# A change to a kernel

A Trainium2 kernel in raw Bass. Each change is traced through the code before it is run; then its result is given, and at the end why.

## The inputs

The reference program's inputs, by name, type and shape:

~~~text
L0_attn_x: float32 [2, 1024, 128]
L0_attn_Wq: float32 [128, 128]
L0_attn_bq: float32 [128]
L0_attn_Wk: float32 [128, 128]
L0_attn_bk: float32 [128]
L0_attn_Wv: float32 [128, 128]
L0_attn_bv: float32 [128]
L0_attn_Wo: float32 [128, 128]
L0_attn_bo: float32 [128]
L0_ffn_Wr: float32 [8, 128]
L0_ffn_br: float32 [8]
L0_ffn_W1: float32 [8, 512, 128]
L0_ffn_b1: float32 [8, 512]
L0_ffn_W2: float32 [8, 128, 512]
L0_ffn_b2: float32 [8, 128]
L1_attn_Wq: float32 [128, 128]
L1_attn_bq: float32 [128]
L1_attn_Wk: float32 [128, 128]
L1_attn_bk: float32 [128]
L1_attn_Wv: float32 [128, 128]
L1_attn_bv: float32 [128]
L1_attn_Wo: float32 [128, 128]
L1_attn_bo: float32 [128]
L1_ffn_Wg: float32 [128, 8]
L1_ffn_W1: float32 [8, 128, 512]
L1_ffn_b1: float32 [8, 512]
L1_ffn_W2: float32 [8, 512, 128]
L1_ffn_b2: float32 [8, 128]
L1_ffn_Ws1: float32 [128, 512]
L1_ffn_bs1: float32 [512]
L1_ffn_Ws2: float32 [512, 128]
L1_ffn_bs2: float32 [128]
~~~

## The kernel

This version passes the check below. Parts that the changes do not touch are left out, as marked.

~~~python
import numpy as np
import concourse.bass as bass
from concourse import mybir
FP32 = mybir.dt.float32
BF16 = mybir.dt.bfloat16
ALU = mybir.AluOpType
ACT = mybir.ActivationFunctionType
AX = mybir.AxisListType
ENG = mybir.EngineType
P = 128
B, S, D = 2, 1024, 128
T = B * S
NT = T // P
TPB = S // P
BANK = 512
NC = T // BANK
CPB = NC // B
F, E = 512, 8
FJ = F // P
H, HD = 16, 8
NEG = 10000.0
EPS = 1e-5
TOPK_EPS = 1e-9
SHARED = 0.1
UNDERFLOW = 105.0
MAX_BLOCKS = 48
GROUP = BANK // P
SLOT = 16
QUADS = 4
MAX_AT, BIAS_AT = HD, HD + 1
GROUPS = [(half, parity) for half in range(2) for parity in range(2)]
NEAR = [2, 2, 3, 3]
NEAR_KEYS = max(NEAR) * P
V_HEAD = 16
V_TILE = H * V_HEAD + V_HEAD
N_EXPS = 3
N_SQUARES = 4
ROUTED_AHEAD = 4
ROUNDING = 1.02
def slope(h):
    return 1.0 / 2.0 ** (h / H)
def head_at(half, quad, parity):
    return 8 * half + 4 * parity + quad
def blocks_of(L):
    return (L + 1) * NT + E - 1
def groups_of(L):
    n = blocks_of(L)
    return [range(g, min(g + GROUP, n)) for g in range(0, n, GROUP)]
class Signal:
    def __init__(self, nc, name, step=1):
        self.sem = nc.alloc_semaphore(name)
        self.n = 0
        self.base = 0
        self.step = step
    def by(self, instruction):
        self.n += self.step
        instruction.then_inc(self.sem, self.step)
        return self.n
    def at(self, k):
        return self.base + k * self.step
class Arm:
    def __init__(self, general):
        self.general = general
        self.near = [TPB] * 4 if general else NEAR
        self.keys = S if general else NEAR_KEYS
        self.searched = TPB if general else 1
    def key_tiles(self, i):
        return TPB
    def search_steps(self, b):
        steps = []
        for c in range(b * CPB, (b + 1) * CPB):
            for t in range(4 * c, 4 * c + 4):
                steps += [("tile", t, piece) for piece in range(self.searched)]
                if t == 4 * c + 1 and c > b * CPB:
                    steps.append(("place", c - 1, 0))
        return steps + [("place", (b + 1) * CPB - 1, 0)]
    def steps(self, b):
        return [(4 * c + g, c, g, j, self.near[g])
                for c in range(b * CPB, (b + 1) * CPB) for g in range(4) for j in range(self.near[g])]
def build(nc, a, out):
    tensor, scalar, vector, gpsimd, sync = nc.tensor, nc.scalar, nc.vector, nc.gpsimd, nc.sync
    def sb(name, shape, dt=FP32):
        return nc.alloc_sbuf_tensor(name, shape, dt)
# ... lines 84 to 128 left out
    before = sb("before", [P, P], BF16)
# ... lines 130 to 141 left out
    routed_x = [nc.dram_tensor(f"routed_x{L}", [blocks_of(L) * P, D], FP32).ap() for L in range(2)]
    routed_y = [nc.dram_tensor(f"routed_y{L}", [blocks_of(L) * P, D], FP32).ap() for L in range(2)]
# ... lines 144 to 161 left out
    SHARE = 10496
    share = sb("share", [P, SHARE])
    def view(at, shape):
        n = int(np.prod(shape))
        assert at + n <= SHARE
        names = "abc"[:len(shape)]
        return share[:, at:at + n].rearrange(f"p ({' '.join(names)}) -> p {' '.join(names)}", **dict(zip(names, shape)))
# ... lines 169 to 176 left out
    kp_general = w2_all[:, :, :, :].rearrange("p e j d -> p (e j d)").rearrange("p (h q k) -> p h q k", h=2, q=2)
    va_general = w1_all[:, :, :].rearrange("p e f -> p (e f)")[:, 0:TPB * V_TILE].rearrange("p (t c) -> p t c", c=V_TILE)
    picked1 = attn
    head_out = xnT[:, :].rearrange("p (t d) -> p t d", d=D)
    l0_cols = sb("l0_cols", [P, 3, NT])
    neg_max, row_sum, inv_sum = (l0_cols[:, n, :] for n in range(3))
    recips = sb("recips", [P, 2, NT])
    psum = nc.alloc_psum_tensor("psum", [P, 8 * BANK], FP32)
    banks = [psum[:, n * BANK:(n + 1) * BANK] for n in range(8)]
    pairs = [psum[:, n * BANK:(n + 2) * BANK] for n in (2, 4, 0)]
    turned = psum[:, 6 * BANK:8 * BANK]
    def sig(name):
        return Signal(nc, name)
    def dma(name):
        return Signal(nc, name, 16)
    eps_made, ident_made, const_made, mask_made, zeros_made, counting_made, ones_made, pads_made = map(sig, (
        "eps_made", "ident_made", "const_made", "mask_made", "zeros_made", "counting_made", "ones_made", "pads_made"))
    x_in = [dma(f"x_in{c}") for c in range(NC)]
    ids_in, biases_in, guard_in, shared_in, stored_out = map(dma, ("ids_in", "biases_in", "guard_in", "shared_in", "stored_out"))
    weights_in = [dma(f"weights_in{L}") for L in range(2)]
    experts_in = [dma(f"experts_in{L}") for L in range(2)]
    zeroed = [dma(f"zeroed{L}") for L in range(2)]
    scattered = [dma(f"scattered{L}") for L in range(2)]
    rows_in = [dma(f"rows_in{i}") for i in range(2)]
    y_stored = [dma(f"y_stored{i}") for i in range(2)]
    picked = [dma(f"picked{i}") for i in range(6)]
    dve_step, act_step, pool_step = sig("dve_step"), sig("act_step"), sig("pool_step")
    moments, std_made, normed, flipped, xnT_made = map(sig, ("moments", "std_made", "normed", "flipped", "xnT_made"))
    bq0_ready, bq1_ready = sig("bq0_ready"), sig("bq1_ready")
    qk_multiplied, qk_made, v_multiplied, v_made = map(sig, ("qk_multiplied", "qk_made", "v_multiplied", "v_made"))
    scored, max_made, exped, probs_flipped, probsT_made, valued, y_made, attn_multiplied, attn_read, attn_made = map(sig, (
        "scored", "max_made", "exped", "probs_flipped", "probsT_made", "valued", "y_made", "attn_multiplied",
        "attn_read", "attn_made"))
    routed, logits_made, centred, exped_logits, counted, counts_read, placed, named = map(sig, (
        "routed", "logits_made", "centred", "exped_logits", "counted", "counts_read", "placed", "named"))
    rows_flipped, rowsT_made, w1_made, up_done, hidden_made, down_done, y_read = map(sig, (
        "rows_flipped", "rowsT_made", "w1_made", "up_done", "hidden_made", "down_done", "y_read"))
    tanh_made, combined, gated, x_made = map(sig, ("tanh_made", "combined", "gated", "x_made"))
    proj_done, proj_read = sig("proj_done"), sig("proj_read")
    squared, summed, norms_read, norms_flipped, flag_made = map(sig, (
        "squared", "summed", "norms_read", "norms_flipped", "flag_made"))
    v1_multiplied, v1_made = sig("v1_multiplied"), sig("v1_made")
    searched, found_read, rows_placed = map(sig, ("searched", "found_read", "rows_placed"))
    shared_up, shared_hidden, shared_down, shared_read = map(sig, ("shared_up", "shared_hidden", "shared_down", "shared_read"))
    s_done, p_made, pv_done, heads_read, merged_made, projected = map(sig, (
        "s_done", "p_made", "pv_done", "heads_read", "merged_made", "projected"))
    every = [eps_made, ident_made, const_made, mask_made, zeros_made, counting_made, ones_made, pads_made, ids_in, biases_in,
             guard_in, shared_in, stored_out, dve_step, act_step, pool_step, moments, std_made, normed, flipped,
             xnT_made, bq0_ready, bq1_ready, qk_multiplied, qk_made, v_multiplied, v_made, scored, max_made, exped,
             probs_flipped, probsT_made, valued, y_made, attn_multiplied, attn_read, attn_made, routed, logits_made,
             centred, exped_logits, counted, counts_read, placed, named, rows_flipped, rowsT_made, w1_made, up_done,
             hidden_made, down_done, y_read, tanh_made, gated, x_made, proj_done, proj_read, squared, summed,
             norms_read, norms_flipped, flag_made, v1_multiplied, v1_made, searched, found_read, rows_placed, combined,
             shared_up, shared_hidden, shared_down, shared_read, s_done, p_made, pv_done, heads_read, merged_made,
             projected]
    every += x_in + weights_in + experts_in + zeroed + scattered + rows_in + y_stored + picked
    N_WEIGHTS = [10, 15]
    def part(c):
        return slice(4 * c, 4 * c + 4)
    def cols(c):
        return slice(c * BANK, (c + 1) * BANK)
    def over_experts(col):
        return col[:, :].unsqueeze(2).to_broadcast([P, NT, E])
    def bias_of(L, i):
        return bvo[:, L, i, :].unsqueeze(1).to_broadcast([P, 4, D])
    blocks_before = [0, blocks_of(0)]
    groups_before = [0, len(groups_of(0))]
    loads_before = [[0, 0], [len(groups_of(0)[i::2]) for i in range(2)]]
    def projections(b):
        c0, c1 = b * CPB, b * CPB + 1
        return [("q", c0, 0), ("q", c0, 1), ("q", c1, 0), ("q", c1, 1), ("near", b, 0), ("near", b, 1), ("all", c1, 0), ("all", c0, 0)]
    def projections_general():
        return [("q", c, half) for c in range(NC) for half in range(2)]
    def keys_of(A, b):
        if A.general:
            return kp_general, va_general
        return kp[:, b, :, :, :], va[:, b * max(NEAR):(b + 1) * max(NEAR), :]
    def ring_bank(n):
        return banks[2 + n % 3]
    def pool_scatter(L):
        gpsimd.wait_ge(placed.sem, placed.at(1 + 2 * L))
        for k in range(L + 1):
            for t in range(NT):
                scattered[L].by(gpsimd.indirect_dma_start(
                    out=routed_x[L][:, :], out_offset=bass.IndirectOffsetOnAxis(ap=slots_u[k][:, t:t + 1], axis=0),
                    in_=xn[:, t, :], in_offset=None))
    def pool_gather(L, k, b, target, signal):
        for t in range(b * TPB, (b + 1) * TPB):
            signal.by(gpsimd.indirect_dma_start(
                out=target[:, t, :], out_offset=None, in_=routed_y[L][:, :],
                in_offset=bass.IndirectOffsetOnAxis(ap=slots_u[k][:, t:t + 1], axis=0)))
    def pool(A):
        eps_made.by(gpsimd.memset(eps[:, :], EPS))
        t = pool_step.by(gpsimd.memset(ident[:, :], 0.0))
        gpsimd.wait_ge(pool_step.sem, t)
        ident_made.by(gpsimd.affine_select(
            out=ident[:, :], in_=ident[:, :], compare_op=ALU.not_equal, fill=1.0, base=0,
            pattern=[[-1, P]], channel_multiplier=1))
        zeros_made.by(gpsimd.memset(zeros[:, :], 0.0))
        t = pool_step.by(gpsimd.memset(mask[:, :], 0.0))
        gpsimd.wait_ge(pool_step.sem, t)
        mask_made.by(gpsimd.affine_select(
            out=mask[:, :], in_=mask[:, :], compare_op=ALU.is_ge, fill=-NEG, base=0,
            pattern=[[-1, P]], channel_multiplier=1))
        ones_made.by(gpsimd.memset(ones_f[:, :], 1.0))
        ones_made.by(gpsimd.memset(ones_b[:, :], 1.0))
        t = pool_step.by(gpsimd.memset(before[:, :], 1.0))
        gpsimd.wait_ge(pool_step.sem, t)
        t = pool_step.by(gpsimd.affine_select(
            out=before[:, :], in_=before[:, :], compare_op=ALU.is_gt, fill=0.0, base=0,
            pattern=[[1, P]], channel_multiplier=-1))
        gpsimd.wait_ge(pool_step.sem, t)
        counting_made.by(gpsimd.tensor_scalar(before[:, :], before[:, :], -1.0, None, ALU.add))
        for e in range(E):
            const_made.by(gpsimd.memset(first_rank[:, e:e + 1], float(E - e)))
        counting_made.by(gpsimd.memset(by_expert[:, :, :], 0.0))
        pads_made.by(gpsimd.memset(max_rows[:, :, :, :], 0.0))
        if not A.general:
            t = pool_step.by(gpsimd.memset(va[:, :, :], 0.0))
            gpsimd.wait_ge(pool_step.sem, t)
            pads_made.by(gpsimd.memset(
                va[:, :, 0:H * V_HEAD].rearrange("p t (h c) -> p t h c", c=V_HEAD)[:, :, :, HD:HD + 1], 1.0))
        gpsimd.wait_ge(normed.sem, normed.at(NC))
        gpsimd.wait_ge(zeroed[0].sem, zeroed[0].at(len(groups_of(0))))
        pool_scatter(0)
        gpsimd.wait_ge(xnT_made.sem, xnT_made.at(NC))
        gpsimd.wait_ge(scattered[0].sem, scattered[0].at(NT))
        for i in range(2):
            gpsimd.wait_ge(y_stored[i].sem, y_stored[i].at(loads_before[1][i]))
        for b in range(B):
            pool_gather(0, 0, b, xn, picked[b])
        gpsimd.wait_ge(normed.sem, normed.at(2 * NC))
        gpsimd.wait_ge(zeroed[1].sem, zeroed[1].at(len(groups_of(1))))
        pool_scatter(1)
        if not A.general:
            gpsimd.wait_ge(flag_made.sem, flag_made.at(1))
        yield
        if A.general:
            t = pool_step.by(gpsimd.memset(va_general[:, :, :], 0.0))
            gpsimd.wait_ge(pool_step.sem, t)
            t = pads_made.by(gpsimd.memset(
                va_general[:, :, 0:H * V_HEAD].rearrange("p t (h c) -> p t h c", c=V_HEAD)[:, :, :, HD:HD + 1], 1.0))
            gpsimd.wait_ge(pads_made.sem, t)
        gpsimd.wait_ge(scattered[1].sem, scattered[1].at(2 * NT))
        for i in range(2):
            gpsimd.wait_ge(y_stored[i].sem, y_stored[i].at(loads_before[1][i] + len(groups_of(1)[i::2])))
        for b in range(B):
            for k in range(2):
                pool_gather(1, k, b, (picked1, xn)[k], picked[2 + 2 * b + k])
        if A.general:
            yield
            for _ in range(2 * B - 1):
                yield
    def sp_weights0():
        ld = weights_in[0]
        for i, name in enumerate(("Wq", "Wk", "Wv", "Wo")):
            ld.by(sync.dma_start(wqkvo0[:, i, :], a[f"L0_attn_{name}"]))
        for i, name in enumerate(("bv", "bo")):
            ld.by(sync.dma_start(bvo[:, 0, i, :], a[f"L0_attn_{name}"].partition_broadcast(P)))
        ld.by(sync.dma_start(router_w[:, 0, :], a["L0_router"]))
        ld.by(sync.dma_start(router_b[:, :], a["L0_ffn_br"].partition_broadcast(P)))
        ld.by(sync.dma_start(b1[:, 0, 0:E, :], a["L0_b1"]))
        ld.by(sync.dma_start(b2_rows[0], a["L0_b2"].partition_broadcast(P).rearrange("p (e d) -> p e d", d=D)))
    def sp_weights1():
        ld = weights_in[1]
        ld.by(sync.dma_start(wq1[:, :, :], a["L1_Wq_slots"]))
        ld.by(sync.dma_start(wk1[:, :, :], a["L1_Wk_slots"]))
# ... lines 344 to 349 left out
        ld.by(sync.dma_start(key_rhs[:, :], a["key_rhs"]))
        for i, name in enumerate(("bv", "bo")):
            ld.by(sync.dma_start(bvo[:, 1, i, :], a[f"L1_attn_{name}"].partition_broadcast(P)))
        ld.by(sync.dma_start(router_w[:, 1, :], a["L1_router"]))
        ld.by(sync.dma_start(b1[:, 1, :, :], a["L1_b1"]))
        ld.by(sync.dma_start(shared_b2[:, :], a["L1_ffn_bs2"].partition_broadcast(P)))
        ld.by(sync.dma_start(limits[:, :], a["limits"]))
    def sp_experts(L):
        experts_in[L].by(sync.dma_start(w1_all[:, :, :], a[f"L{L}_W1"].rearrange("e d f -> d e f")))
        experts_in[L].by(sync.dma_start(w2_all[:, :, :, :].rearrange("p e j d -> p (e j) d"),
                                        a[f"L{L}_W2"].rearrange("e (j p) d -> p (e j) d", p=P)))
    def sp_zero(L):
        for group in groups_of(L):
            m = len(group)
            zeroed[L].by(sync.dma_start(
                routed_x[L][group[0] * P:(group[0] + m) * P, :].rearrange("(k p) d -> p k d", p=P),
                zeros[:, :].unsqueeze(1).to_broadcast([P, m, D])))
    def sp_routed(L):
        groups = groups_of(L)
        g0 = groups_before[L]
        def load_rows(g):
            if g0 + g >= 2:
                sync.wait_ge(rows_flipped.sem, rows_flipped.at(g0 + g - 1 if g >= 2 else g0))
            b0, m = groups[g][0], len(groups[g])
            rows_in[g % 2].by(sync.dma_start(
                rows[:, g % 2, 0:m, :], routed_x[L][b0 * P:(b0 + m) * P, :].rearrange("(k p) d -> p k d", p=P)))
        sync.wait_ge(scattered[L].sem, scattered[L].at(NT * (L + 1)))
        load_rows(0)
        load_rows(1)
        for g in range(len(groups)):
            if g + 2 < len(groups):
                load_rows(g + 2)
            b0, m = groups[g][0], len(groups[g])
            sync.wait_ge(y_read.sem, y_read.at(blocks_before[L] + groups[g][-1] + 1))
            y_stored[g % 2].by(sync.dma_start(
                routed_y[L][b0 * P:(b0 + m) * P, :].rearrange("(k p) d -> p k d", p=P), y_rows[:, g % 2, 0:m, :]))
    def sp(A):
        ids_in.by(sync.dma_start(ids[:, :, :], a["ids"]))
        x_dram = a["L0_attn_x"].rearrange("b (t p) d -> p (b t) d", p=P)
        for c in range(NC):
            x_in[c].by(sync.dma_start(x[:, part(c), :], x_dram[:, part(c), :]))
            if c == 0:
                for i, name in enumerate(("bq", "bk")):
                    biases_in.by(sync.dma_start(bqk0[:, i:i + 1], a[f"L0_attn_{name}"].rearrange("(p o) -> p o", o=1)))
        sp_weights0()
        sp_experts(0)
        sync.wait_ge(zeros_made.sem, zeros_made.at(1))
# ... lines 397 to 418 left out
    def pe_flip_xn(c, bank):
        for k in range(4):
            last = tensor.transpose(bank[:, k * P:(k + 1) * P], xn[:, 4 * c + k, :], ident[:, :])
        flipped.by(last)
    def pe_logits(L, c, bank):
        for t in range(4 * c, 4 * c + 4):
            last = tensor.matmul(bank[:, t * E:(t + 1) * E], xnT[:, t * P:(t + 1) * P], router_w[:, L, :],
                                 start=True, stop=True)
        routed.by(last)
    def pe_counts(L, bank):
        n = E * NT
        flat = chosen[:, :, :].rearrange("p e t -> p (e t)")
        tensor.wait_ge(counting_made.sem, counting_made.at(2))
        tensor.wait_ge(ones_made.sem, ones_made.at(2))
        tensor.wait_ge(centred.sem, centred.at(L + 1))
        tensor.matmul(bank[:, 0:n], before[:, :], flat, start=True, stop=True)
        counted.by(tensor.matmul(bank[:, n:2 * n], ones_b[:, :], flat, start=True, stop=True))
    def pe_routed(L):
# ... lines 437 to 439 left out
        def flip_rows(g):
            tensor.wait_ge(rows_in[g % 2].sem, rows_in[g % 2].at(loads_before[L][g % 2] + g // 2 + 1))
            if g >= 2:
                tensor.wait_ge(rowsT_made.sem, rowsT_made.at(g0 + g - 1))
            for k in range(len(groups[g])):
                last = tensor.transpose(banks[g % 2][:, k * P:(k + 1) * P], rows[:, g % 2, k, :], ident[:, :])
            rows_flipped.by(last)
        def up(b):
            g, k = divmod(b, GROUP)
            value[b] = nc.values_load(block_expert[L][0:1, b:b + 1], engines=[ENG.PE], min_val=0, max_val=E - 1)
            if k == 0:
                tensor.wait_ge(rowsT_made.sem, rowsT_made.at(g0 + g + 1))
            if b >= 2:
                tensor.wait_ge(hidden_made.sem, hidden_made.at(b0 + b - 1))
            tensor.wait_ge(w1_made.sem, w1_made.at(b0 + b + 1))
            for j in range(FJ):
                last = tensor.matmul(banks[2 + b % 2][:, j * P:(j + 1) * P], w1_block[:, b % 2, j * P:(j + 1) * P],
                                     rowsT[:, g % 2, k * P:(k + 1) * P], start=True, stop=True)
            up_done.by(last)
        def down(b):
            if b >= 4:
                tensor.wait_ge(y_read.sem, y_read.at(b0 + b - 3))
            tensor.wait_ge(hidden_made.sem, hidden_made.at(b0 + b + 1))
            for j in range(FJ):
                last = tensor.matmul(banks[4 + b % 4][:, 0:D], hidden[:, b % 3, j, :],
                                     w2_all[:, bass.ds(value[b], 1), j, :].rearrange("p o d -> p (o d)"),
                                     start=(j == 0), stop=(j == FJ - 1))
            down_done.by(last)
        tensor.wait_ge(named.sem, named.at(L + 1))
        tensor.wait_ge(experts_in[L].sem, experts_in[L].at(2))
        flip_rows(0)
        up(0)
# ... lines 472 to 478 left out
    def pe_l0_attention(A, b, beside):
        first = b * TPB
        def score(t):
            if t >= first + 2:
                tensor.wait_ge(exped.sem, exped.at(t - 1))
            w = A.key_tiles(t - first) * P
            for at in range(0, w, BANK):
                m = min(BANK, w - at)
                last = tensor.matmul(pairs[t % 2][:, at:at + m], qT[:, t * P:(t + 1) * P],
                                     kT[:, b * S + at:b * S + at + m], start=True, stop=True)
            scored.by(last)
        def flip_probs(t):
            if t > first:
                tensor.wait_ge(probsT_made.sem, probsT_made.at(t))
            tensor.wait_ge(exped.sem, exped.at(t + 1))
            for j in range(A.key_tiles(t - first)):
                last = tensor.transpose(turned[:, j * P:(j + 1) * P], probs[:, t % 2, j * P:(j + 1) * P], ident[:, :])
            probs_flipped.by(last)
        def value(t):
            n = A.key_tiles(t - first)
            if t > first:
                tensor.wait_ge(y_made.sem, y_made.at(t))
            tensor.wait_ge(probsT_made.sem, probsT_made.at(t + 1))
            for j in range(n):
                last = tensor.matmul(banks[0][:, 0:P], v[:, b * TPB + j, :], probsT[:, t % 2, j * P:(j + 1) * P],
                                     start=(j == 0), stop=(j == n - 1))
            valued.by(last)
        def project(t):
            if t > first:
                tensor.wait_ge(attn_read.sem, attn_read.at(t))
            tensor.wait_ge(y_made.sem, y_made.at(t + 1))
            attn_multiplied.by(tensor.matmul(banks[1][:, 0:D], yT[:, t % 2, :], wqkvo0[:, 3, :], start=True, stop=True))
        score(first)
        score(first + 1)
        for t in range(first, first + TPB):
            flip_probs(t)
            if t + 2 < first + TPB:
                score(t + 2)
            for step in beside.get(t - first, ()):
# ... lines 518 to 521 left out
    def pe_l0_last(b):
        t = (b + 1) * TPB - 1
        tensor.wait_ge(attn_read.sem, attn_read.at(t))
        tensor.wait_ge(y_made.sem, y_made.at(t + 1))
        attn_multiplied.by(tensor.matmul(banks[1][:, 0:D], yT[:, t % 2, :], wqkvo0[:, 3, :], start=True, stop=True))
    def pe_projections(A, jobs, n0, b):
# ... lines 528 to 543 left out
        def window(c):
            return slice(48 - 16 * c, 48 - 16 * c + 64)
        for k, (kind, c, half) in enumerate(jobs):
            n = n0 + k
            bank = ring_bank(n)
# ... lines 549 to 568 left out
    def sums_behind(b, k):
        return 6 * b + max(0, min(4, k - 1))
    def piece_of(A, b, piece):
        if A.general:
            return piece * BANK, BANK
        return S - NEAR_KEYS, NEAR_KEYS
    def pe_near(A, bank, b, half, k0, w):
        tensor.matmul(bank[:, 0:w], wk1[:, half, :], xnT[:, b * S + k0:b * S + k0 + w], start=True, stop=False)
        proj_done.by(tensor.matmul(bank[:, 0:w], key_lhs[:, half, :], key_rhs[:, k0:k0 + w], start=False, stop=True))
    def pe_values1(t0, n, bank):
        for k in range(n):
            last = tensor.matmul(bank[:, k * D:(k + 1) * D], xnT[:, (t0 + k) * P:(t0 + k + 1) * P], wv1[:, :],
                                 start=True, stop=True)
        v1_multiplied.by(last)
    def pe_search(A, b, step, taken):
        kind, at, piece = step
# ... lines 585 to 599 left out
        keys, _ = keys_of(A, b)
# ... lines 601 to 610 left out
    def pe_shared_up(n):
        c, j = divmod(n, FJ)
        if n > 0:
            tensor.wait_ge(shared_hidden.sem, shared_hidden.at(n))
        shared_up.by(tensor.matmul(banks[6], shared_w1[:, j * P:(j + 1) * P], xnT[:, cols(c)], start=True, stop=True))
    def pe_shared_down(n):
        c, k = divmod(n, 4)
        if k == 0:
            if c > 0:
                tensor.wait_ge(shared_read.sem, shared_read.at(c))
            tensor.wait_ge(shared_hidden.sem, shared_hidden.at(FJ * c + FJ))
        for j in range(FJ):
            last = tensor.matmul(banks[7][:, k * D:(k + 1) * D], hT[:, c % 2, j, k * P:(k + 1) * P], shared_w2[:, j, :],
                                 start=(j == 0), stop=(j == FJ - 1))
        if k == 3:
            shared_down.by(last)
# ... lines 627 to 647 left out
    def pe_heads(A, batches):
# ... lines 649 to 651 left out
        def take():
            n = ring[0]
            ring[0] += 1
            if n >= 2:
                tensor.wait_ge(heads_read.sem, heads_read.at(n - 1))
            return banks[6 + n % 2]
# ... lines 658 to 671 left out
        def project(c):
            bank = take()
            tensor.wait_ge(merged_made.sem, merged_made.at(c + 1))
            for k in range(4):
                last = tensor.matmul(bank[:, k * D:(k + 1) * D], mergedT[:, c % 2, k * P:(k + 1) * P], wo1[:, :],
                                     start=True, stop=True)
            projected.by(last)
# ... lines 679 to 696 left out
        scores(s0, steps[0])
        for s, step in enumerate(steps):
            if s + 1 < len(steps):
                scores(s0 + s + 1, steps[s + 1])
            multiply(s0 + s, step)
        project((batches[-1] + 1) * CPB - 1)
    def steps_before(A, b):
        return b * len(A.steps(0))
    def search_taken(A, b):
        return b * sum(2 if s[0] == "tile" else 1 for s in A.search_steps(0))
    def pe(A):
        tensor.wait_ge(ident_made.sem, ident_made.at(1))
# ... lines 709 to 721 left out
        for c in range(NC):
# ... lines 723 to 726 left out
            if c == 1:
                tensor.wait_ge(weights_in[0].sem, weights_in[0].at(N_WEIGHTS[0]))
            if c > 0:
                project0(c - 1)
# ... lines 731 to 738 left out
        def free_of_counts():
            tensor.wait_ge(logits_made.sem, logits_made.at(1))
            tensor.wait_ge(counts_read.sem, counts_read.at(1))
        pe_l0_attention(A, 0, {0: [free_of_counts]})
        pe_l0_last(0)
        tensor.wait_ge(attn_read.sem, attn_read.at(TPB))
        tensor.wait_ge(probsT_made.sem, probsT_made.at(TPB))
        pe_routed(0)
        tensor.wait_ge(hidden_made.sem, hidden_made.at(blocks_of(0)))
        tensor.wait_ge(y_read.sem, y_read.at(blocks_of(0)))
        def flips(*chunks):
            for c in chunks:
                tensor.wait_ge(normed.sem, normed.at(NC + c + 1))
                pe_flip_xn(c, banks[2 + c])
        pe_l0_attention(A, 1, {TPB - 1: [lambda: flips(0, 1)]})
        tensor.wait_ge(weights_in[1].sem, weights_in[1].at(N_WEIGHTS[1]))
        tensor.wait_ge(guard_in.sem, guard_in.at(1))
        tensor.wait_ge(probsT_made.sem, probsT_made.at(NT))
# ... lines 757 to 778 left out
        for _ in jobs:
# ... lines 780 to 782 left out
        else:
            pe_values1(TPB - max(NEAR), max(NEAR), banks[6])
            jobs = pe_projections(A, projections(1), 8, 1)
        for _ in range(4):
# ... lines 787 to 789 left out
        for _ in jobs:
            pass
        if not A.general:
            tensor.wait_ge(v1_made.sem, v1_made.at(1))
            pe_values1(2 * TPB - max(NEAR), max(NEAR), banks[6])
        tensor.wait_ge(logits_made.sem, logits_made.at(2))
        tensor.wait_ge(counts_read.sem, counts_read.at(2))
# ... lines 797 to 810 left out
        for b in range(B):
# ... lines 812 to 817 left out
            for piece in range(2):
                if piece == 1 or b > 0:
                    tensor.wait_ge(v1_made.sem, v1_made.at(2 * b + piece))
                pe_values1(b * TPB + 4 * piece, 4, banks[6])
            tensor.wait_ge(proj_read.sem, proj_read.at(2 * NC + 4 * (b + 1)))
            tensor.wait_ge(v1_made.sem, v1_made.at(2 * b + 2))
# ... lines 824 to 831 left out
    def act_root(i, c):
        scalar.wait_ge(moments.sem, moments.at(i + 1))
        std_made.by(scalar.activation(std[:, part(c)], mv[:, part(c), 1], ACT.Sqrt, bias=eps[:, 0:1]))
    def act_copy_xnT(i, c, bank):
        scalar.wait_ge(flipped.sem, flipped.at(i + 1))
        xnT_made.by(scalar.activation(xnT[:, cols(c)], bank, ACT.Copy))
    def act_routed(L, func):
        b0 = blocks_before[L]
        scalar.wait_ge(weights_in[L].sem, weights_in[L].at(N_WEIGHTS[L]))
        scalar.wait_ge(named.sem, named.at(L + 1))
        for b in range(blocks_of(L)):
# ... lines 843 to 850 left out
    def act_l0_attention(A, b, beside):
        first = b * TPB
        def exp(t):
            w = A.key_tiles(t - first) * P
            if t >= 2:
                scalar.wait_ge(probs_flipped.sem, probs_flipped.at(t - 1))
            scalar.wait_ge(max_made.sem, max_made.at(t + 1))
            exped.by(scalar.activation(probs[:, t % 2, 0:w], pairs[t % 2][:, 0:w], ACT.Exp,
                                       bias=neg_max[:, t:t + 1], accum_out=row_sum[:, t:t + 1]))
        exp(first)
        for t in range(first, first + TPB):
            w = A.key_tiles(t - first) * P
            if t >= 2:
                scalar.wait_ge(valued.sem, valued.at(t - 1))
            scalar.wait_ge(probs_flipped.sem, probs_flipped.at(t + 1))
            probsT_made.by(scalar.activation(probsT[:, t % 2, 0:w], turned[:, 0:w], ACT.Copy))
            if t + 1 < first + TPB:
                exp(t + 1)
            for step in beside.get(t - first, ()):
                step()
            if t >= 2:
                scalar.wait_ge(attn_multiplied.sem, attn_multiplied.at(t - 1))
            scalar.wait_ge(valued.sem, valued.at(t + 1))
            y_made.by(scalar.activation(yT[:, t % 2, :], banks[0][:, 0:P], ACT.Copy))
    def act_tanh0(c):
        scalar.wait_ge(picked[c // 2].sem, picked[c // 2].at(TPB))
        tanh_made.by(scalar.activation(ffn[:, part(c), :], xn[:, part(c), :], ACT.Tanh, scale=0.5))
    def act_projections(A, jobs, n0, i0):
        i = i0
        for k, (kind, c, half) in enumerate(jobs):
            n = n0 + k
            bank = ring_bank(n)
            scalar.wait_ge(proj_done.sem, proj_done.at(n + 1))
            if kind == "near":
                act_near(A, c, half, 0, bank)
            elif kind == "q":
                t = proj_read.by(scalar.activation(qp[:, half, cols(c)], bank, ACT.Identity, bias=bq1_made[:, half:half + 1],
                                                   scale=HD ** -0.5))
                if A.general:
                    yield
                    continue
                if i >= N_SQUARES:
                    scalar.wait_ge(summed.sem, summed.at(i - N_SQUARES + 1))
                scalar.wait_ge(proj_read.sem, t)
                squared.by(scalar.activation(squares[:, i % N_SQUARES, :], qp[:, half, cols(c)], ACT.Square))
                i += 1
            else:
                b = c // CPB
                if c % CPB == CPB - 1:
                    t = act_step.by(scalar.mul(last_key[:, b:b + 1], bank[:, BANK - 1:BANK], -1.0))
                    scalar.wait_ge(act_step.sem, t)
                if i >= N_SQUARES:
                    scalar.wait_ge(summed.sem, summed.at(i - N_SQUARES + 1))
                proj_read.by(scalar.activation(squares[:, i % N_SQUARES, :], bank, ACT.Square, bias=last_key[:, b:b + 1]))
                i += 1
            yield
    def act_near(A, b, half, piece, bank):
        keys, _ = keys_of(A, b)
        k0, w = piece_of(A, b, piece)
        at = k0 - (S - A.keys)
        scalar.activation(keys[:, half, 0, at:at + w], bank[:, 0:w], ACT.Copy, scale=slot_cols[:, 0:1])
        proj_read.by(scalar.activation(keys[:, half, 1, at:at + w], bank[:, 0:w], ACT.Copy, scale=slot_cols[:, 1:2]))
    def act_shared_up(n):
        c, j = divmod(n, FJ)
        if j == 0 and c >= 2:
            scalar.wait_ge(shared_down.sem, shared_down.at(c - 1))
        scalar.wait_ge(shared_up.sem, shared_up.at(n + 1))
        shared_hidden.by(scalar.activation(hT[:, c % 2, j, :], banks[6], ACT.Silu, bias=b1[:, 1, E, j:j + 1]))
    def act_heads(A, batches, beside):
        s0 = steps_before(A, batches[0])
        for s in range(sum(len(A.steps(b)) for b in batches)):
            n = s0 + s
            for half in range(2):
# ... lines 924 to 932 left out
    def act(A):
# ... lines 934 to 936 left out
        def project0(c):
            for i in range(2):
                scalar.wait_ge(qk_multiplied.sem, qk_multiplied.at(2 * c + i + 1))
                bank = banks[2 + 2 * (c % 2) + i]
                if i == 0:
                    qk_made.by(scalar.activation(qT[:, cols(c)], bank, ACT.Relu, bias=bq0_scaled[:, 0:1], scale=float(D) ** -0.5))
                else:
                    qk_made.by(scalar.activation(kT[:, cols(c)], bank, ACT.Relu, bias=bqk0[:, 1:2]))
# ... lines 945 to 957 left out
        def copies(*chunks):
            for c in chunks:
                act_copy_xnT(NC + c, c, banks[2 + c])
        act_l0_attention(A, 1, {
            3: [lambda: act_tanh0(0), lambda: act_tanh0(1)],
            5: [lambda: act_root(NC, 0), lambda: act_root(NC + 1, 1), lambda: act_tanh0(2), lambda: act_tanh0(3)],
            7: [lambda: scalar.wait_ge(weights_in[1].sem, weights_in[1].at(N_WEIGHTS[1])), lambda: copies(0, 1)],
        })
        act_root(NC + 2, 2)
# ... lines 967 to 981 left out
        for _ in jobs:
# ... lines 983 to 987 left out
        for _ in jobs:
# ... lines 989 to 1000 left out
        def gate(c):
            scalar.wait_ge(combined.sem, combined.at(c + 1))
            tanh_made.by(scalar.activation(picked1[:, part(c), :], ffn[:, part(c), :], ACT.Tanh, scale=0.5))
# ... lines 1004 to 1021 left out
    def dve_moments(c):
        for t in range(4 * c, 4 * c + 4):
            last = dve_step.by(vector.bn_stats(stats[:, t, :], x[:, t, :]))
        vector.wait_ge(dve_step.sem, last)
        for t in range(4 * c, 4 * c + 4):
            last = vector.bn_aggr(mv[:, t, :], stats[:, t, :])
        moments.by(last)
    def dve_normalise(i, c):
        vector.wait_ge(std_made.sem, std_made.at(i + 1))
        last = dve_step.by(vector.reciprocal(rstd[:, part(c)], std[:, part(c)]))
        vector.wait_ge(dve_step.sem, last)
        for t in range(4 * c, 4 * c + 4):
            last = vector.tensor_scalar(xn[:, t, :], x[:, t, :], mv[:, t, 0:1], rstd[:, t:t + 1], ALU.subtract, ALU.mult)
        normed.by(last)
# ... lines 1036 to 1049 left out
    def dve_dispatch(L, bank):
# ... lines 1051 to 1085 left out
        last = dve_step.by(vector.tensor_tensor(
            place[:, :, :], place[:, :, :], base[:, 0:E].unsqueeze(2).to_broadcast([P, E, NT]), ALU.add))
        for k, o in enumerate(as_et):
            yield
            vector.wait_ge(dve_step.sem, last)
# ... lines 1091 to 1104 left out
    def dve_route_top_one():
        vector.wait_ge(const_made.sem, const_made.at(E))
        vector.wait_ge(ones_made.sem, ones_made.at(2))
        vector.wait_ge(counting_made.sem, counting_made.at(2))
        vector.wait_ge(routed.sem, routed.at(NC))
        flat = banks[0][:, 0:NT * E].rearrange("p (t e) -> p t e", e=E)
        t = logits_made.by(vector.tensor_tensor(
            logits[:, :, :], flat, router_b[:, :].unsqueeze(1).to_broadcast([P, NT, E]), ALU.add))
        yield
        vector.wait_ge(logits_made.sem, t)
        yield from dve_one_hot(logits, hot[0], top1)
        yield from dve_dispatch(0, banks[1])
# ... lines 1117 to 1143 left out
    def dve_routed(L):
# ... lines 1145 to 1147 left out
        def copy_rowsT(g):
            m = len(groups[g]) * P
            if g >= 2:
                vector.wait_ge(up_done.sem, up_done.at(b0 + groups[g - 2][-1] + 1))
            vector.wait_ge(rows_flipped.sem, rows_flipped.at(g0 + g + 1))
            rowsT_made.by(vector.tensor_copy(rowsT[:, g % 2, 0:m], banks[g % 2][:, 0:m]))
        def fetch_w1(b):
            value[b] = nc.values_load(block_expert[L][0:1, b:b + 1], engines=[ENG.DVE], min_val=0, max_val=E - 1)
            if b >= 2:
                vector.wait_ge(up_done.sem, up_done.at(b0 + b - 1))
            w1_made.by(vector.tensor_copy(
                w1_block[:, b % 2, :], w1_all[:, bass.ds(value[b], 1), :].rearrange("p o f -> p (o f)")))
        vector.wait_ge(experts_in[L].sem, experts_in[L].at(2))
        if L == 1:
            vector.wait_ge(shared_in.sem, shared_in.at(3))
# ... lines 1163 to 1166 left out
        for b in range(n_blocks):
# ... lines 1168 to 1172 left out
            if k == 0 and g >= 2:
                vector.wait_ge(y_stored[g % 2].sem, y_stored[g % 2].at(loads_before[L][g % 2] + g // 2))
            vector.wait_ge(down_done.sem, down_done.at(b0 + b + 1))
            y_read.by(vector.tensor_tensor(
                y_rows[:, g % 2, k, :], banks[4 + b % 4][:, 0:D],
                b2_rows[L][:, bass.ds(value[b], 1), :].rearrange("p o d -> p (o d)"), ALU.add))
    def dve_gate0(c):
        vector.wait_ge(attn_made.sem, attn_made.at(4 * c + 4))
        vector.wait_ge(tanh_made.sem, tanh_made.at(c + 1))
        last = dve_step.by(vector.scalar_tensor_tensor(
            out=ffn[:, part(c), :], in0=ffn[:, part(c), :], scalar=1.0, in1=xn[:, part(c), :], op0=ALU.add, op1=ALU.mult))
        vector.wait_ge(dve_step.sem, last)
        last = dve_step.by(vector.scalar_tensor_tensor(
            out=ffn[:, part(c), :], in0=ffn[:, part(c), :], scalar=0.5, in1=attn[:, part(c), :], op0=ALU.mult, op1=ALU.mult))
        vector.wait_ge(dve_step.sem, last)
        t = x_made.by(vector.tensor_tensor(x[:, part(c), :], x[:, part(c), :], ffn[:, part(c), :], ALU.add))
        vector.wait_ge(x_made.sem, t)
    def dve_gate1(c):
        vector.wait_ge(tanh_made.sem, tanh_made.at(NC + c + 1))
        last = dve_step.by(vector.tensor_scalar(picked1[:, part(c), :], picked1[:, part(c), :], 0.5, 0.5, ALU.mult, ALU.add))
        vector.wait_ge(dve_step.sem, last)
        last = dve_step.by(vector.tensor_tensor(picked1[:, part(c), :], picked1[:, part(c), :], ffn[:, part(c), :], ALU.mult))
        vector.wait_ge(dve_step.sem, last)
        last = dve_step.by(vector.tensor_tensor(ffn[:, part(c), :], picked1[:, part(c), :], bias_of(1, 1), ALU.mult))
        vector.wait_ge(dve_step.sem, last)
        last = gated.by(vector.tensor_tensor(x[:, part(c), :], x[:, part(c), :], ffn[:, part(c), :], ALU.add))
        vector.wait_ge(gated.sem, last)
    def dve_l0_attention(A, b, beside):
        first = b * TPB
        def scale(t):
            i = t - first
            w = A.key_tiles(i) * P
            pair = pairs[t % 2]
            vector.wait_ge(scored.sem, scored.at(t + 1))
            if (i + 1) * P < w:
                vector.tensor_scalar(pair[:, (i + 1) * P:w], pair[:, (i + 1) * P:w], -NEG, None, ALU.add)
            last = dve_step.by(vector.tensor_tensor(pair[:, i * P:(i + 1) * P], pair[:, i * P:(i + 1) * P], mask[:, :], ALU.add))
            vector.wait_ge(dve_step.sem, last)
            max_made.by(vector.tensor_reduce(neg_max[:, t:t + 1], pair[:, 0:w], AX.X, ALU.max, negate=True))
        def output(t):
            vector.wait_ge(exped.sem, exped.at(t + 1))
            last = dve_step.by(vector.reciprocal(inv_sum[:, t:t + 1], row_sum[:, t:t + 1]))
            vector.wait_ge(attn_multiplied.sem, attn_multiplied.at(t + 1))
            vector.wait_ge(dve_step.sem, last)
            last = attn_read.by(vector.scalar_tensor_tensor(
                out=attn[:, t, :], in0=banks[1][:, 0:D], scalar=inv_sum[:, t:t + 1], in1=bvo[:, 0, 1, :],
                op0=ALU.mult, op1=ALU.add))
            vector.wait_ge(attn_read.sem, last)
            attn_made.by(vector.tensor_relu(attn[:, t, :], attn[:, t, :]))
        scale(first)
        scale(first + 1)
        for t in range(first, first + TPB):
            if t + 2 < first + TPB:
                scale(t + 2)
            for step in beside.get(t - first, ()):
                step()
            if t > first:
                output(t - 1)
        output(first + TPB - 1)
    def dve_values1(A, b, piece, n, at, tiles):
        _, values = keys_of(A, b)
        vector.wait_ge(v1_multiplied.sem, v1_multiplied.at(n + 1))
        for k in range(tiles):
            last = vector.tensor_tensor(
                values[:, at + k, 0:H * V_HEAD].rearrange("p (h c) -> p h c", c=V_HEAD)[:, :, 0:HD],
                banks[6][:, k * D:(k + 1) * D].rearrange("p (h d) -> p h d", d=HD),
                bvo[:, 1, 0, :].rearrange("p (h d) -> p h d", d=HD), ALU.add)
        v1_made.by(last)
    def dve_search(A, b, step, taken):
        kind, at, piece = step
# ... lines 1243 to 1270 left out
    def search_count(A, k):
        n = 0
        for b in range(B):
            for i, (kind, _, _) in enumerate(A.search_steps(b)):
                n += 2 if kind == "tile" else 1
                if k < n:
                    return b * len(A.search_steps(0)) + i + 1
    def dve_shared(c):
        vector.wait_ge(shared_down.sem, shared_down.at(c + 1))
        shared_read.by(vector.scalar_tensor_tensor(
            out=ffn[:, part(c), :], in0=banks[7].rearrange("p (k d) -> p k d", d=D), scalar=SHARED,
            in1=shared_b2[:, :].unsqueeze(1).to_broadcast([P, 4, D]), op0=ALU.mult, op1=ALU.add))
    def dve_guard():
        vector.wait_ge(norms_flipped.sem, norms_flipped.at(1))
        last = dve_step.by(vector.tensor_reduce(
            norm_row[:, :, :, :], banks[7][0:1, 0:P].rearrange("o (w b c h) -> o w b h c", w=2, b=B, c=CPB), AX.X, ALU.max))
        vector.wait_ge(dve_step.sem, last)
        last = dve_step.by(vector.tensor_tensor(norm_row[:, 0, :, :], norm_row[:, 0, :, :], norm_row[:, 1, :, :], ALU.mult))
        vector.wait_ge(dve_step.sem, last)
        last = dve_step.by(vector.tensor_tensor(
            norm_row[:, 0, :, :], norm_row[:, 0, :, :], limits[:, :].unsqueeze(1).to_broadcast([1, B, H]), ALU.subtract))
        vector.wait_ge(dve_step.sem, last)
        last = dve_step.by(vector.tensor_reduce(
            worst[:, :], norm_row[:, 0, :, :].rearrange("o b h -> o (b h)"), AX.X, ALU.max))
        vector.wait_ge(dve_step.sem, last)
        flag_made.by(vector.tensor_scalar(flag[:, :], worst[:, :], 0.0, None, ALU.is_lt))
    def dve_combine(c):
        last = None
        for k, (source, weight) in enumerate(((picked1, weight1), (xn, weight2))):
            vector.wait_ge(picked[2 + 2 * (c // 2) + k].sem, picked[2 + 2 * (c // 2) + k].at(TPB))
            if last is not None:
                vector.wait_ge(dve_step.sem, dve_step.by(last))
            for t in range(4 * c, 4 * c + 4):
                last = vector.scalar_tensor_tensor(
                    out=ffn[:, t, :], in0=source[:, t, :], scalar=weight[:, t:t + 1], in1=ffn[:, t, :],
                    op0=ALU.mult, op1=ALU.add)
        combined.by(last)
    def dve_heads(A, batches, beside):
        ring = [batches[0] * CPB * 5]
        u_first = 4 * batches[0] * CPB
        done = steps_before(A, batches[0])
        def take():
            n = ring[0]
            ring[0] += 1
            return banks[6 + n % 2]
        def project(c):
            bank = take()
            vector.wait_ge(projected.sem, projected.at(c + 1))
            dve_output(A, c, bank)
        for u in range(u_first, u_first + 4 * CPB * len(batches)):
# ... lines 1321 to 1343 left out
    def dve_output(A, c, bank):
        rows_ = bank.rearrange("p (k d) -> p k d", d=D)
        if A.general or c == 0:
            heads_read.by(vector.tensor_copy(head_out[:, part(c), :], rows_))
            return
        dve_finish(c, rows_, heads_read)
    def dve_finish(c, heads, signal):
        last = signal.by(vector.tensor_tensor(picked1[:, part(c), :], heads, picked1[:, part(c), :], ALU.mult))
        vector.wait_ge(signal.sem, last)
        x_made.by(vector.tensor_tensor(x[:, part(c), :], x[:, part(c), :], picked1[:, part(c), :], ALU.add))
    def dve_finish_copied(A, c):
        vector.wait_ge(heads_read.sem, heads_read.at(5 * NC if A.general else 6))
        dve_finish(c, head_out[:, part(c), :], dve_step)
    def dve(A):
        def values0(c):
            vector.wait_ge(v_multiplied.sem, v_multiplied.at(c + 1))
            t = v_made.by(vector.tensor_tensor(v[:, part(c), :], banks[6 + c % 2].rearrange("p (k d) -> p k d", d=D),
                                               bias_of(0, 0), ALU.add))
            vector.wait_ge(v_made.sem, t)
            v_made.by(vector.tensor_relu(v[:, part(c), :], v[:, part(c), :]))
        for c in range(NC):
            vector.wait_ge(x_in[c].sem, x_in[c].at(1))
            dve_moments(c)
            if c > 0:
# ... lines 1368 to 1371 left out
        dve_normalise(NC - 1, NC - 1)
        vector.wait_ge(weights_in[0].sem, weights_in[0].at(N_WEIGHTS[0]))
        values0(0)
        values0(1)
        routing = dve_route_top_one()
        for _ in range(ROUTED_AHEAD):
# ... lines 1378 to 1380 left out
        vector.wait_ge(mask_made.sem, mask_made.at(1))
        dve_l0_attention(A, 0, {i: [lambda: next(routing, None)] * 2 for i in range(TPB)})
        for _ in routing:
            pass
        dve_routed(0)
        vector.wait_ge(weights_in[1].sem, weights_in[1].at(N_WEIGHTS[1]))
        bq1_ready.by(vector.scalar_tensor_tensor(out=bq1_made[:, :], in0=bq1[:, :], scalar=HD ** -0.5,
                                                 in1=slot_cols[:, 2:4], op0=ALU.mult, op1=ALU.add))
# ... lines 1389 to 1401 left out
        for _ in range(ROUTED_AHEAD + 1):
# ... lines 1403 to 1405 left out
        for _ in routing:
# ... lines 1407 to 1453 left out
    for program in quick:
        for _ in program:
            pass
    for s in every:
        s.base = s.n
    with nc.If(held < 1):
# ... lines 1460 to 1466 left out
def bf16_bits(values):
    return (np.ascontiguousarray(values, np.float32).view(np.uint32) >> 16).astype(np.uint16)
def in_slots(columns):
    out = np.zeros(columns.shape[:-1] + (2, P), np.float32)
    for half in range(2):
        for quad in range(QUADS):
            for parity in range(2):
                at, h = 32 * quad + SLOT * parity, head_at(half, quad, parity)
                out[..., half, at:at + HD] = columns[..., h * HD:(h + 1) * HD]
    return out
def kernel(**inputs):
# ... lines 1478 to 1489 left out
    for L in range(2):
# ... lines 1491 to 1495 left out
    wo = np.zeros((P, D), np.float32)
    for at, (half, parity) in enumerate(GROUPS):
        for quad in range(QUADS):
            h = head_at(half, quad, parity)
# ... lines 1500 to 1528 left out
    aps = {k: nc.dram_tensor(k, v.shape, mybir.dt.from_np(v.dtype), kind="ExternalInput").ap() for k, v in arrays.items()}
    out = nc.dram_tensor("y", (B, S, D), FP32, kind="ExternalOutput").ap()
# ... lines 1531 to 1534 left out
~~~

## The check

Each version is built for the chip and then run in the instruction-level simulator with its race detector on. The run must end, and the outputs must be finite and agree with the reference within bounds. A version can fail by a data race, a semaphore race, a deadlock, NaN or inf, wrong values, a read of memory that it has not written, or a refusal by the build. The simulator fills memory that was never written with NaN and refuses most reads of bytes that still belong to an earlier tile.

## Change 1, to the kernel above

~~~diff
--- before.py
+++ after.py
@@ -34,6 +34,7 @@
 V_HEAD = 16
 V_TILE = H * V_HEAD + V_HEAD
 N_EXPS = 3
+IN_FLIGHT = 2
 N_SQUARES = 4
 ROUTED_AHEAD = 4
 ROUNDING = 1.02
@@ -257,11 +258,15 @@
         gpsimd.wait_ge(placed.sem, placed.at(1 + 2 * L))
         for k in range(L + 1):
             for t in range(NT):
+                if k * NT + t >= IN_FLIGHT:
+                    gpsimd.wait_ge(scattered[L].sem, scattered[L].at(k * NT + t - IN_FLIGHT + 1))
                 scattered[L].by(gpsimd.indirect_dma_start(
                     out=routed_x[L][:, :], out_offset=bass.IndirectOffsetOnAxis(ap=slots_u[k][:, t:t + 1], axis=0),
                     in_=xn[:, t, :], in_offset=None))
     def pool_gather(L, k, b, target, signal):
-        for t in range(b * TPB, (b + 1) * TPB):
+        for n, t in enumerate(range(b * TPB, (b + 1) * TPB)):
+            if n >= IN_FLIGHT:
+                gpsimd.wait_ge(signal.sem, signal.at(n - IN_FLIGHT + 1))
             signal.by(gpsimd.indirect_dma_start(
                 out=target[:, t, :], out_offset=None, in_=routed_y[L][:, :],
                 in_offset=bass.IndirectOffsetOnAxis(ap=slots_u[k][:, t:t + 1], axis=0)))
~~~

### Trace

1. The hunks, in order.
 - Hunk 1 adds the Python constant `IN_FLIGHT = 2`. It touches no memory.
 - Hunk 2, in `pool_scatter`, puts `gpsimd.wait_ge(scattered[L].sem, scattered[L].at(k * NT + t - IN_FLIGHT + 1))` before each scatter from the third on. It touches `scattered[L]`, with the scatters reading `xn` and `slots_u` and writing `routed_x[L]`.
 - Hunk 3, in `pool_gather`, numbers the gathers by `n` and puts `gpsimd.wait_ge(signal.sem, signal.at(n - IN_FLIGHT + 1))` before each from n = 2. It touches the `picked` signals, with targets `xn` or `picked1`.

2. Do the indices stay right? NT = 16 and TPB = 8. `enumerate(range(b * TPB, (b + 1) * TPB))` yields the same t as before, so b = 1 still covers 8..15. Every operand of both indirect DMAs is unchanged, and a wait on the Pool queue is already used throughout `pool`. No new name is read before it exists, since `IN_FLIGHT` is module-level. Closed.

3. Can the waits be met at all? `dma(name)` builds a step of 16, and `at(k)` is base + 16k.
 - `pool_scatter(0)`: at t = 2 the threshold is base + 16 with two DMAs issued (total 32). At t = 8 it is base + 112 with eight issued (128). At t = 15 it is base + 224 with fifteen issued (240).
 - `pool_scatter(1)`: the index runs to 31, where the threshold is base + 480 with 496 issued. At k = 1, t = 0 the index is 16, so the threshold is base + 240 with 256 issued.
 - Gathers: n = 2 waits for base + 16 with 32 issued, and n = 7 for base + 96 with 112 issued.
 Each threshold lies below what is already issued, and those DMAs need nothing further from Pool. No cycle forms.

4. Does each picked signal start at its base? Layer 0 uses `picked[b]`, that is 0 and 1; layer 1 uses `picked[2 + 2 * b + k]`, that is 2 to 5. Each gets exactly one run of eight gathers per arm, and `s.base = s.n` moves the base for the other arm. The count from zero fits.

5. Which increments meet the new wait? Before scatter 2, scatters 0 and 1 have both been issued with nothing between them, both on `scattered[0].sem`. The wait is for base + 16.
 The Trainium skill's page on DMA says that the 16 is sixteen separate +1 writes, one per engine, from engines that finish independently. It also says that, with two DMAs in flight on one semaphore, a wait for the first's full count can pass through early increments of the second.
 So base + 16 can be 16 from scatter 0, or 10 from scatter 0 and 6 from scatter 1. Being on one Pool queue does not help: the same page gives no order across the 16 engines.

6. Does a later trip close this? At t = 8 the wait for base + 112 certifies seven DMAs only if no increment of scatter 7 is counted, but scatter 7 is already in flight. The last trip, base + 224 with scatter 14 in flight, has the same shape. The gathers repeat it: at n = 2, gathers 0 and 1 share `picked[0]`. An intermediate value of one semaphore is being taken as a statement about one DMA, and no line separates the contributors.

7. Do existing waits on DMA signals look the same? Pool and SP wait for `scattered[L].at(NT)` or `scattered[L].at(NT * (L + 1))`, the whole total. Gather readers wait for `picked[...].at(TPB)`, again the total.
 `rows_in` and `y_stored` do count group by group, but they have two semaphores by parity. `load_rows(g + 2)` follows `rows_flipped`, which follows the wait on load g, so one load is in flight per semaphore. For `y_stored`, `dve_routed` waits for the earlier store before it refills `y_rows`, ahead of the `y_read` on which the next store waits. The new waits are the only printed ones of their kind.

8. Is data harmed? Consumers still wait for full totals, and the scatters needed no order among themselves before. The values and memory order therefore stay as they were. What breaks is the meaning of the wait, which a race detector on semaphores would judge even though no byte is read early.

9. Forecast. Deadlock, operand faults and wrong values close in steps 2 to 4 and 8. The fault of step 5 arises on the third scatter of layer 0 on every run: a wait for base + 16 that increments of two unordered DMAs can meet. A semaphore race should be reported there first. The remaining doubt is whether the detector treats DMAs from one queue as ordered.

Verdict before the run: it fails with a semaphore race (chance of passing: 11 in 100).

### Result

The version failed with a semaphore race.

~~~text
SemaphoreRace: Pool (I-92) waits for semaphore $123 scattered0 >= 16, which can be met by Pool (I-86) (incremented it to 16) and also by Pool (I-89) (incremented it to 32): on hardware the wait may pass after either.
~~~

## Trying a fix

Step 5 found it. I-86 and I-89 are scatters 0 and 1 on scattered0 (`scattered[0]`), and the wait for 16 precedes scatter 2. A repair must count everything issued, so both bounded loops, `pool_scatter` and `pool_gather`, should drain each group of `IN_FLIGHT`.

~~~diff
--- before.py
+++ after.py
@@ -259,6 +259,6 @@
         for k in range(L + 1):
             for t in range(NT):
-                if k * NT + t >= IN_FLIGHT:
-                    gpsimd.wait_ge(scattered[L].sem, scattered[L].at(k * NT + t - IN_FLIGHT + 1))
+                if k * NT + t > 0 and (k * NT + t) % IN_FLIGHT == 0:
+                    gpsimd.wait_ge(scattered[L].sem, scattered[L].at(k * NT + t))
                 scattered[L].by(gpsimd.indirect_dma_start(
                     out=routed_x[L][:, :], out_offset=bass.IndirectOffsetOnAxis(ap=slots_u[k][:, t:t + 1], axis=0),
@@ -266,6 +266,6 @@
     def pool_gather(L, k, b, target, signal):
         for n, t in enumerate(range(b * TPB, (b + 1) * TPB)):
-            if n >= IN_FLIGHT:
-                gpsimd.wait_ge(signal.sem, signal.at(n - IN_FLIGHT + 1))
+            if n > 0 and n % IN_FLIGHT == 0:
+                gpsimd.wait_ge(signal.sem, signal.at(n))
             signal.by(gpsimd.indirect_dma_start(
                 out=target[:, t, :], out_offset=None, in_=routed_y[L][:, :],
~~~

Before scatter 2 the wait is for base + 32, which needs both issued DMAs in full; scatter 2 follows that wait in program order. The same holds at every even index and in the gathers, so no uncounted increment is in flight and at most two DMAs are. Each threshold equals what is already issued, so no deadlock forms, and the totals stay. A second fault hidden in the left-out lines is the small remaining risk. Chance of passing: 94 in 100.

The patched version passed the check.

The run confirms that the patched waits raise no semaphore race; the patched version was not run on a chip. It cures the fault, because each wait asks for all that was issued on its signal. It gives up the overlap of one pair with the next. The try's "must count everything issued" is too strict: a semaphore for each of the two in-flight slots, each waited on before its slot is reused, would also separate the increments. The forecast's "at most two DMAs are" fails across gather calls: gathers 6 and 7 on `picked[0]` may be open when `picked[1]` gets two more. The gather hunk was not tested alone.

## Why change 1 failed

The deciding rule is that, on a semaphore that DMAs raise, a wait for at least a count is safe from an increment it did not count only if that increment is ordered after the wait, or after the increments that the wait counted. The two scatters had neither order. The Trainium skill's DMA page gives the mechanism, and asks for one semaphore per in-flight slot. Before the change these lines were safe because the printed consumers waited only for whole totals.

On a chip the throttle could pass early, but the printed consumers still wait for whole totals, so no data depends on it (not run on a chip).

The trace in hindsight. The forecast was right, and step 5 decided it: two scatters issued with nothing between them, one semaphore, and a wait for the first 16. The counts of step 3 hold, so the waits could always be met. Step 6 named the same shape in the gathers; the run stopped before reporting one there, and the patched version mends both loops. Step 9's doubt, whether DMAs from one queue count as ordered, is settled for these two scatters: sharing the Pool queue does not order their increments of one semaphore. Step 4's "per arm" rests partly on left-out lines.

To carry over. When a wait asks for an intermediate count of a semaphore that DMAs raise, check each increment that it does not count: it must be ordered after the wait, or after the increments that the wait counts. For DMAs already in flight on one semaphore neither order holds without a wait or an explicit drain between them; draining a whole group, or giving each in-flight slot its own semaphore, restores it.
